# A change to a kernel

A Trainium2 kernel in raw Bass. Each change is traced through the code before it is run; then its result is given, and at the end why.

## The inputs

From the reference program:

~~~python
kernel_name = 'mk_adj_resnorm_d2_adj_r2_572d19'
_drawn_inputs = setup_inputs
def setup_inputs(seed: int=0):
    np.random.seed(seed)
    _w = jnp.asarray
    def _rec_inputs():
        import jax
        import jax.numpy as jnp
        _gk = jax.random.key(seed)
        x = -0.0002928 + 1 * jax.random.normal(jax.random.fold_in(_gk, 1), (8192, 128), jnp.float32)
        _a = jax.random.bernoulli(jax.random.fold_in(_gk, 2), 0.00195312, (8192, 8192))
        _a = jnp.logical_or(_a, jnp.swapaxes(_a, -1, -2))
        _a = jnp.logical_or(_a, jnp.eye(8192, dtype=bool))
        adj = _a.astype(jnp.int32)
        return (x, adj)
    x, adj = _rec_inputs()
    def _L0_gnn_setup():
        import jax, jax.numpy as jnp
        import numpy as np
        N = 8192
        F_IN = 128
        F_OUT = 128
        key = jax.random.key(seed)
        k1, k2, k3 = jax.random.split(key, 3)
        x = jax.random.normal(k1, (N, F_IN), dtype=jnp.float32)
        adj = jax.random.randint(k2, (N, N), 0, 2, dtype=jnp.int32)
        stdv = np.sqrt(6.0 / (2 * F_IN + F_OUT)).astype(np.float32)
        weight = jax.random.uniform(k3, (2 * F_IN, F_OUT), dtype=jnp.float32, minval=-stdv, maxval=stdv)
        bias = jnp.zeros((F_OUT,), dtype=jnp.float32)
        return {'x': x, 'adj': adj, 'weight': weight, 'bias': bias}
    _L0_gnn_all = _L0_gnn_setup()
    _L0_gnn_in = {k: v for k, v in _L0_gnn_all.items() if k in ('weight', 'bias')}
    del _L0_gnn_all
    def _L1_gnn_setup():
        import jax, jax.numpy as jnp
        import numpy as np
        N, IN_DIM, OUT_DIM = (4096, 128, 128)
        key = jax.random.key(seed)
        k1, k2, k3, k4 = jax.random.split(key, 4)
        x = jax.random.normal(k1, (N, IN_DIM), dtype=jnp.float32)
        adj = jax.random.randint(k2, (N, N), 0, 2, dtype=jnp.int32)
        W = jax.random.normal(k3, (OUT_DIM, IN_DIM), dtype=jnp.float32) / np.sqrt(IN_DIM)
        a = jax.random.normal(k4, (2 * OUT_DIM,), dtype=jnp.float32) / np.sqrt(2 * OUT_DIM)
        return {'x': x, 'adj': adj, 'W': W, 'a': a}
    _L1_gnn_all = _L1_gnn_setup()
    _L1_gnn_in = {k: v for k, v in _L1_gnn_all.items() if k in ('W', 'a')}
    del _L1_gnn_all
    return {'x': x, 'adj': adj, 'L0_gnn_weight': _L0_gnn_in['weight'], 'L0_gnn_bias': _L0_gnn_in['bias'], 'L1_gnn_W': _L1_gnn_in['W'], 'L1_gnn_a': _L1_gnn_in['a']}
def setup_inputs(seed=0):
    import zlib
    import numpy as np
    out = dict(_drawn_inputs(seed))
    spreads = {'L0_gnn_bias': (0.0, 0.1)}
    factors = {}
    for name, (base, spread) in spreads.items():
        noise = np.random.default_rng([zlib.crc32(name.encode()), seed]).standard_normal(out[name].shape)
        drawn = base * np.exp(spread * noise) if base else spread * noise
        out[name] = jnp.asarray(drawn.astype(out[name].dtype))
    for name, factor in factors.items():
        out[name] = (out[name] * factor).astype(out[name].dtype)
    return out
~~~

## The kernel

This version passes the check below. Parts that the changes do not touch are left out, as marked.

~~~python
import itertools
import math
from contextlib import ExitStack
import concourse.bass as bass
from concourse import mybir
def bass_two_graph_layers(
    nc: bass.Bass,
    x: bass.AP,
    adj: bass.AP,
    w0: bass.AP,
    b0: bass.AP,
    w1: bass.AP,
    a1: bass.AP,
    out: bass.AP,
):
    fp32, fp16, fp8 = mybir.dt.float32, mybir.dt.float16, mybir.dt.float8e4
    i32, u32 = mybir.dt.int32, mybir.dt.uint32
    ALU, ACT, AX = mybir.AluOpType, mybir.ActivationFunctionType, mybir.AxisListType
    N, F = x.shape
    P = 128
    QUAD = 32
    NQ = P // QUAD
    BYTES = 4
    JQ = N // NQ
    NB = JQ // (QUAD * BYTES)
    NBLK = NB * BYTES
    TILES = N // P
    GROUP = 4
    GROUPS = TILES // GROUP
    TW = NB * P
    SLOTS = 6
    CHECKS = 2
    QUARTERS = 4
    QBLK = NBLK // QUARTERS
    KEPT_F = F - 1
    COUNT = KEPT_F
    HCOLS = F
    GCOLS = F + 1
    XCOLS = 2 * F + 8
    LO = F
    FIRST_INLINE = 3
    EARLY = FIRST_INLINE * GROUP
    CATCH = 12
    CAUGHT = [2, 3, 4]
    CTILES = GROUP * len(CAUGHT)
    CWORDS = P * max(CAUGHT)
    def bands_of(g):
        return g - 1 if g >= FIRST_INLINE else 0
    def done_of(g):
        return bands_of(g) if g >= FIRST_INLINE else CAUGHT[g]
    XSCALE = 4096.0
    X_MAX, X_MIN = 15.0, 2.0 ** -14
    W_SHIFT = 8.0 * math.log(2.0)
    E_ABOVE = 3.0 * math.log(2.0)
    W_CAP = W_SHIFT + E_ABOVE + 0.01
    E_BELOW = 7.0
    W_NORM2 = 7.0
    EPS = 1e-5
    EDGE = [128.0, 128.0, 192.0, 144.0]
    KEPT_BIT = [4, 6, 2, 0]
    KEPT = [1 << bit for bit in KEPT_BIT]
    FOREIGN = 0x8A
    UNPACKED_BIT, UNPACKED = 4, 2.0 ** -5
    BIT_SCALE = [UNPACKED / edge for edge in EDGE]
    PAIRS = GROUPS // 2 - 1
    def every_byte(b):
        return b * 0x01010101
# ... lines 68 to 77 left out
    VERDICT = 8
    order_of = {g: j for j, g in enumerate(loads)}
    def last_turn(j):
        return turn_of[GROUP * loads[j] + GROUP - 1]
    def store_of(g):
        return g // 2 if g < 2 * PAIRS else g - PAIRS
    def stored_bit(g, c):
        return KEPT_BIT[c] + (g % 2 if g < 2 * PAIRS else 0)
    STORES = store_of(GROUPS - 1) + 1
    KEEP_UNTIL = {1: 8, 0: 12}
    store_order = [2, 3, 1, 4, 5, 0, 6, 7, 8]
    stored_at = {n: place for place, n in enumerate(store_order)}
    packed_dram = nc.dram_tensor("packed_adj", (STORES, P, TW), u32, kind="Internal").ap()
    part_dram = nc.dram_tensor("partial_sums", (GROUPS, P, GROUP * HCOLS), fp32, kind="Internal").ap()
    h_dram = nc.dram_tensor("g_h_rows", (N, GCOLS), fp32, kind="Internal").ap()
    x1_dram = nc.dram_tensor("g_x1_rows", (N, F), fp32, kind="Internal").ap()
    e_dram = nc.dram_tensor("g_e_row", (TILES, P), fp32, kind="Internal").ap()
    adj_chunks = adj.rearrange("i (a j) -> (i a) j", a=NQ)
    RUN = 2 * BYTES
    x_quarters = x.rearrange("(a s b w c) f -> s a w b (c f)", a=NQ, s=QUARTERS, b=NBLK // QUARTERS // RUN, w=QUAD, c=RUN)
# ... lines 98 to 107 left out
    with ctx:
        def sb(name, shape, dt):
            return ctx.enter_context(nc.sbuf_tensor(name, shape, dt))
        def ps(name):
            return ctx.enter_context(nc.psum_tensor(name, [P, 512], fp32))
        def sem(name):
            return ctx.enter_context(nc.semaphore(name))
# ... lines 115 to 129 left out
        c_lo = sb("caught_lo", [P, HCOLS], fp32)
# ... lines 131 to 154 left out
        verdict = sb("verdict", [1, 4], fp32)
        flag = sb("flag", [1, 1], i32)
        shift = sb("shift", [P, 1], fp32)
        top_row = sb("top_row", [P, 1], fp32)
        adj_flat = adj_in[:, :, :].rearrange("p s j -> p (s j)")
        packed_in = adj_flat[:, 0:4 * TW].bitcast(u32).rearrange("p (s w) -> p s w", s=4)
        part_in = adj_flat[:, 4 * TW:4 * TW + 5 * GROUP * HCOLS].bitcast(fp32).rearrange("p (s n) -> p s n", s=5)
        y_out = edges[:, :, :, :].rearrange("p h r j -> p (h r j)").bitcast(fp32)\
            .rearrange("p (s c f) -> p s c f", s=4, c=GROUP)
        weighted_rows = parts1[:, :, 0:2 * HCOLS]
        words_of_turn = [edgesT[:, 0, :], edgesT[:, 1, :], packed[:, 1, :], packed[:, 0, :]]
        def late_blocks(first, last):
            return parts1[:, first:last, :].rearrange("p n f -> p (n f)").bitcast(u32)
        words_of_pair = [late_blocks(48, 64)[:, 0:TW], late_blocks(32, 48)[:, 0:TW]] + [packed[:, 1, :]] * (PAIRS - 2)
        CBLOCK = 20
# ... lines 170 to 172 left out
        c_words = late[:, 0:ends[0]].rearrange("p (k w) -> p k w", k=2)
        c_part = late[:, ends[0]:ends[1]].bitcast(fp32).rearrange("p (c f) -> p c f", c=GROUP)
# ... lines 175 to 187 left out
        ps_catT = ps("ps_catT")
        ps_y = ps("ps_y")
        ps_x1T = ps("ps_x1T")
        ps_h = ps("ps_h")
        ps_small = ps("ps_small")
        sums = [ps_agg[0], ps_agg[1], ps_part, ps_y]
        ps_caught = ps_small
        xT = x_all
        ps_xT = [ps_catT, ps_x1T]
        ps_u = [ps_y, ps_h]
        ps_v = [ps_y, ps_part]
        g_banks = [ps_agg[1], ps_small]
        s_xfirst = sem("x_first_words_landed")
# ... lines 201 to 223 left out
        s_joined = sem("pair_joined")
# ... lines 225 to 266 left out
        s_cunp = sem("caught_words_unpacked")
        s_csum = sem("caught_summed")
        s_clo = sem("caught_lo_copied")
        s_ckept = sem("caught_kept")
        s_cst = sem("caught_stored")
        s_pkld = [sem(f"packed_landed{s}") for s in range(5)]
        s_partld = [sem(f"partial_landed{s}") for s in range(5)]
        s_unp = sem("unpacked")
        s_sum1 = sem("sum1_done")
        s_padd = sem("partial_added")
        s_sum1r = sem("sum1_read")
        s_rden = sem("rdenominator_made")
        s_z1 = sem("z1_made")
        s_z1last = sem("last_feature1_made")
# ... lines 281 to 313 left out
        def wait(eng, semaphore, count):
            if not isinstance(count, int) or count > 0:
                eng.wait_ge(semaphore, count)
        def wait_apart(eng, *waits):
            waits = [(semaphore, count if isinstance(count, int) else eng.to_reg(count)) for semaphore, count in waits]
            eng.wait_ge(s_fill, 1)
            for semaphore, count in waits:
                wait(eng, semaphore, count)
        def on(t, lag):
            return 0 <= t - lag < TILES
        def catching(t):
            return 0 <= t - CATCH < CTILES
        def inline(t):
            return EARLY <= t < TILES
        FIRST_AFTER = [8, 10, 12, 14]
        WARM = [6, 8]
        def v_groups(t):
            return [2 * t, 2 * t + 1] if 2 * t < GROUPS else []
        def contract(eng, bank, words, moving, blocks, first, last):
            rows = words.bitcast(fp8).rearrange("p (b i c) -> p b c i", i=P, c=BYTES)
            cols = moving.shape[2]
            for n in blocks:
                done = eng.matmul(bank[:, 0:cols], rows[:, n // BYTES, n % BYTES, :], moving[:, n, :],
                                  start=(n == first), stop=(n == last))
            return done
        def general_loop(eng, step):
            for layer in range(2):
                step(layer, 0)
                with eng.Fori(1, TILES) as t:
                    step(layer, t)
        def g_before(eng, layer, t):
            if layer == 0:
                wait(eng, g_hc, t)
            elif isinstance(t, int):
                eng.wait_ge(g_hc, TILES)
            else:
                eng.wait_ge(g_out, t)
        def exponents_at(g):
            return GROUP * g + 7 if g > 0 else 9
        def weighted_at(g):
            return exponents_at(g) + 1
        ALL_STORED = [16 * NQ * sum(1 for j in range(GROUPS - 1) if j % 4 == s) for s in range(4)]
        def load_first_words(eng, a):
            eng.dma_start(x_all[QUAD * a:QUAD * (a + 1), 0:RUN, :].rearrange("p c f -> p (c f)"),
                          x_quarters[0, a][:, 0, :]).then_inc(s_xfirst, 16)
        def load_x(eng, s, a, landed):
            first = 1 if s == 0 else 0
            eng.dma_start(x_all[QUAD * a:QUAD * (a + 1), QBLK * s + RUN * first:QBLK * (s + 1), :]
                          .rearrange("p (b c) f -> p b (c f)", c=RUN), x_quarters[s, a][:, first:, :])\
                .then_inc(landed, 16)
        def store_last_rows(eng, a):
            j = GROUPS - 1
            eng.dma_start(out_groups[loads[j]][a, :, GROUP - 1, :],
                          y_out[QUAD * a:QUAD * (a + 1), j % 4, GROUP - 1, :]).then_inc(s_outl, 16)
        @block.sync
        def _(sp):
# ... lines 370 to 376 left out
            def store_words(n):
                if n < PAIRS:
                    source, words = words_of_pair[n], slice(bands_of(2 * n) * P, TW)
                    sp.wait_ge(s_joined, n + 1)
                else:
                    g = n + PAIRS
                    source, words = packed[:, g % 2, :], slice(bands_of(g) * P, TW)
                    sp.wait_ge(s_pack, GROUP * (g + 1))
                wait(sp, s_pkst, 16 * stored_at[n])
                sp.dma_start(packed_dram[n][:, words], source[:, words]).then_inc(s_pkst, 16)
            def store_partial(g):
                sp.wait_ge(s_partk, GROUP * (g + 1) - EARLY)
                wait(sp, s_partst, 16 * (g - FIRST_INLINE))
                sp.dma_start(part_dram[g], partial[:, g % 2, :, :].rearrange("p c f -> p (c f)")).then_inc(s_partst, 16)
            def store_caught(k):
                sp.wait_ge(s_ckept, GROUP * (k + 1))
                sp.dma_start(part_dram[k], c_part[:, :, :].rearrange("p c f -> p (c f)")).then_inc(s_cst, 16)
            for g in range(GROUPS - 1):
                if g >= FIRST_INLINE:
                    store_partial(g)
                if g >= 2 * PAIRS or g % 2 == 1 and store_of(g) not in KEEP_UNTIL:
                    store_words(store_of(g))
                for n in KEEP_UNTIL:
                    if g == KEEP_UNTIL[n] - 1:
                        store_words(n)
                if 0 <= g - CATCH // GROUP < len(CAUGHT):
                    store_caught(g - CATCH // GROUP)
            sp.wait_ge(s_pkst, 16 * (STORES - 1))
            sp.wait_ge(s_check, CHECKS * (GROUPS - 1))
            words0 = slice(done_of(0) * P, TW)
            sp.dma_start(packed[:, 0, words0], packed_dram[store_of(0)][:, words0])\
                .then_inc(s_pkld[4], 16)
            store_words(STORES - 1)
            store_partial(GROUPS - 1)
            def load_group(j):
                g, s = loads[j], (j - 1) % 4
                words = slice(done_of(g) * P, TW)
                sp.wait_ge(s_pkst, 16 * (stored_at[store_of(g)] + 1))
                sp.dma_start(packed_in[:, s, words], packed_dram[store_of(g)][:, words]).then_inc(s_pkld[s], 16)
                if g >= FIRST_INLINE:
                    sp.wait_ge(s_partst, 16 * (g - FIRST_INLINE + 1))
                sp.dma_start(part_in[:, s, :], part_dram[g]).then_inc(s_partld[s], 16)
            def store_rows(j):
                sp.wait_ge(s_out, last_turn(j) + 1)
                for a in range(NQ):
                    sp.dma_start(out_groups[loads[j]][a], y_out[QUAD * a:QUAD * (a + 1), j % 4, :, :])\
                        .then_inc(s_outst[j % 4], 16)
            sp.wait_ge(s_conv, NQ * TILES)
            sp.wait_ge(s_cst, 16 * len(CAUGHT))
            sp.dma_start(part_in[:, 4, :], part_dram[0]).then_inc(s_partld[4], 16)
            for j in range(1, 5):
                load_group(j)
            store_rows(0)
            for j in range(1, GROUPS - 1, 2):
                if j + 4 < GROUPS:
# ... lines 432 to 453 left out
            with sp.Else():
                def step(layer, t):
# ... lines 456 to 464 left out
                    sp.dma_start(g_adj, adj_tiles[t]).then_inc(g_landed, 16)
                    sp.dma_start(g_x, (x_tiles if layer == 0 else x1_tiles)[t]).then_inc(g_xrow, 16)
                general_loop(sp, step)
        @block.scalar
        def _(act):
# ... lines 470 to 477 left out
            def copy_even_xT(j):
                act.wait_ge(s_xT, j + 1)
                act.activation(xT[:, GROUP * j:GROUP * (j + 1), :].rearrange("p c i -> p (c i)"), ps_xT[0][:, :],
                               ACT.Copy).then_inc(s_xTc[0], 1)
            def split_u(j):
                act.wait_ge(s_u, j + 1)
                act.activation(parts0[:, GROUP * j:GROUP * (j + 1), 0:KEPT_F],
                               ps_u[j % 2][:, :].rearrange("p (c f) -> p c f", c=GROUP)[:, :, 0:KEPT_F], ACT.Copy,
                               scale=XSCALE)\
                    .then_inc(s_hi0, 1)
            def convert(t, r):
                m = NQ * t + r
                act.wait_ge(s_adj[m % SLOTS], 16 * (m // SLOTS + 1))
                wait(act, s_tr, m - NQ + 1)
                act.activation(edges[:, r // 2, r % 2, :], adj_in[:, m % SLOTS, :], ACT.Copy,
                               scale=EDGE[t % GROUP], saturate=False).then_inc(s_conv, 1)
            def copy_x1T(t):
                act.wait_ge(s_x1T, t + 1)
                wait(act, s_h, t)
                act.activation(x1T[:, :], ps_x1T[:, 0:P], ACT.Copy).then_inc(s_x1Tc, 1)
            def copy_h(t):
                act.wait_ge(s_h, t + 1)
                wait(act, s_lo1, t // GROUP - 1)
                act.activation(h_row[:, t // GROUP % 2, t % GROUP, :], ps_h[:, 0:HCOLS], ACT.Copy).then_inc(s_hc, 1)
            def deviation(t):
                act.wait_ge(s_stats, t + 1)
                wait(act, s_rstd, t)
                act.activation(std[:, 0:1], mean_var[:, 0, 1:2], ACT.Sqrt, bias=eps[:, :]).then_inc(s_std, 1)
            def weights(g):
                e = h_row[:, g % 2, :, COUNT]
                act.wait_ge(s_exponent, g + 1)
                act.activation(e, e, ACT.Exp).then_inc(s_w, 1)
            def weighted_hi(g):
                act.wait_ge(s_wh, g + 1)
                if GROUP * g == CBLOCK:
                    act.wait_ge(s_cst, 16 * len(CAUGHT))
                for n in KEEP_UNTIL:
                    if g == KEEP_UNTIL[n]:
                        act.wait_ge(s_pkst, 16 * (stored_at[n] + 1))
                act.activation(parts1[:, GROUP * g:GROUP * (g + 1), 0:HCOLS], h_row[:, g % 2, :, :], ACT.Copy)\
                    .then_inc(s_hi1, 1)
            for j in range(GROUPS + 1):
# ... lines 520 to 525 left out
            act.wait_ge(s_w1T, 1)
            act.activation(w1T[:, 0:F + 1], ps_small[:, 0:F + 1], ACT.Copy).then_inc(s_w1Tc, 1)
            for t in range(TILES + 3):
                if on(t + 1, 0):
# ... lines 530 to 560 left out
            with act.Else():
                def step(layer, t):
# ... lines 563 to 566 left out
                    for c in range(NBLK // 4):
                        act.wait_ge(g_T, NBLK // 4 * u + c + 1)
                        wait(act, g_used, NBLK // 4 * u + c - 1)
                        act.activation(g_blockT[:, c % 2, :], g_banks[c % 2][:, :], ACT.Copy).then_inc(g_Tc, 1)
                    if layer == 0:
                        act.wait_ge(g_catT, t + 1)
                        act.activation(catT[:, :], ps_catT[:, 0:2 * P], ACT.Copy).then_inc(g_catTc, 1)
                    act.wait_ge(g_stats, u + 1)
                    act.activation(std[:, 0:1], mean_var[:, 0, 1:2], ACT.Sqrt, bias=eps[:, :]).then_inc(g_std, 1)
# ... lines 576 to 583 left out
        def _(pe):
# ... lines 585 to 596 left out
            def dense(j):
                pe.wait_ge(s_xTc[j % 2], j // 2 + 1)
                wait(pe, s_lo0, j - 1)
                for c in range(GROUP):
                    last = pe.matmul(ps_u[j % 2][:, c * F:(c + 1) * F], xT[:, GROUP * j + c, :], w0_agg[:, :],
                                     start=True, stop=True)
                last.then_inc(s_u, 1)
            def dense_self(j):
                if j == 0:
                    pe.wait_ge(s_self, 1)
                wait(pe, s_vkept, j - 1)
                for c in range(GROUP):
                    last = pe.matmul(ps_v[j % 2][:, c * F:(c + 1) * F], xT[:, GROUP * j + c, :], w0_self[:, :],
                                     start=True, stop=True)
                last.then_inc(s_v, 1)
# ... lines 612 to 622 left out
            pe.transpose(ps_small[:, 0:P], w1_sb[:, :], ident[:, :])
            pe.matmul(ps_small[:, F:F + 1], w1_sb[:, :], a2_sb[:, :], start=True, stop=True).then_inc(s_w1T, 1)
            def first_layer(t):
                pe.wait_ge(s_tr, NQ * (t + 1))
                wait(pe, s_z, t - 1)
                if t == 0:
                    pe.wait_ge(s_lo0, GROUPS)
                contract(pe, ps_agg[t % 2], edgesT[:, t % 2, :], parts0[:, :, 0:LO + KEPT_F],
                         range(NBLK), 0, NBLK - 1).then_inc(s_agg, 1)
            def transpose_x1(t):
                pe.wait_ge(s_x1, t + 1)
                wait(pe, s_x1Tc, t)
                pe.transpose(ps_x1T[:, 0:P], x_all[:, t, :], ident[:, :]).then_inc(s_x1T, 1)
            def hidden(t):
                if t == 0:
                    pe.wait_ge(s_w1c, 2)
                pe.wait_ge(s_x1Tc, t + 1)
                wait(pe, s_hc, t)
                pe.matmul(ps_h[:, 0:HCOLS], x1T[:, :], w1_cols[:, :], start=True, stop=True).then_inc(s_h, 1)
            def second_layer_inline(t):
                bands = bands_of(t // GROUP)
                if t == EARLY:
                    pe.wait_ge(s_vkept, GROUPS)
                pe.wait_ge(s_lo1, bands)
                wait(pe, s_partk, t - EARLY)
                contract(pe, ps_part, edgesT[:, t % 2, :], weighted_rows, range(0, bands * GROUP), 0, bands * GROUP - 1)\
                    .then_inc(s_part, 1)
            def caught(i):
                blocks = GROUP * CAUGHT[i // GROUP]
                if i == 0:
                    pe.wait_ge(s_shift, 1)
                pe.wait_ge(s_cunp, i + 1)
                wait(pe, s_ckept, i)
                contract(pe, ps_caught, c_words[:, i % 2, :], weighted_rows, range(blocks), 0, blocks - 1).then_inc(s_csum, 1)
            def second_layer(u, blocks):
                first = GROUP * done_of(turns[u] // GROUP)
                last = contract(pe, sums[u % 4], words_of_turn[u % 4], weighted_rows, blocks, first, NBLK - 1)
                if blocks[-1] == NBLK - 1:
                    last.then_inc(s_sum1, 1)
            for t in range(TILES):
# ... lines 663 to 665 left out
                if on(t, 3):
                    hidden(t - 3)
                for j in v_groups(t):
                    dense_self(j)
                if inline(t):
                    second_layer_inline(t)
                if catching(t):
                    caught(t - CATCH)
                if t == 7:
                    pe.wait_ge(s_max0, 1)
                    pe.transpose(ps_small[0:1, 0:P], gate[:, 7:8], ident[:, :]).then_inc(s_max0T, 1)
                if t == 8:
                    pe.wait_ge(s_neg, 1)
                    pe.matmul(ps_small[:, 0:1], ones[0:1, :], verdict[0:1, 2:3], start=True, stop=True)\
                        .then_inc(s_bc, 1)
            FIRST = GROUP * done_of(0)
            READY = GROUP * (GROUPS - 2)
# ... lines 683 to 720 left out
            with pe.Else():
                pe.wait_ge(s_sum1r, TILES)
                def step(layer, t):
# ... lines 724 to 728 left out
                    def blocks_product(c):
                        pe.wait_ge(g_Tc, NBLK // 4 * u + c + 1)
                        for b in range(4):
                            n = 4 * c + b
                            last = pe.matmul(ps_agg[0][:, 0:GCOLS], g_blockT[:, c % 2, b * P:(b + 1) * P],
                                             g_mat[:, n, :], start=(n == 0), stop=(n == NBLK - 1))
                        last.then_inc(g_used, 1)
                    for c in range(NBLK // 4):
                        wait(pe, g_Tc, NBLK // 4 * u + c - 1)
                        for b in range(4):
                            n = 4 * c + b
# ... lines 740 to 745 left out
                    if layer == 0:
                        pe.wait_ge(g_agg, t + 1)
                        pe.wait_ge(g_xrow, 16 * (t + 1))
                        pe.transpose(ps_catT[:, 0:P], agg[:, :], ident[:, :])
                        pe.transpose(ps_catT[:, P:2 * P], g_x, ident[:, :]).then_inc(g_catT, 1)
                        pe.wait_ge(g_catTc, t + 1)
                        pe.matmul(ps_y[:, 0:F], catT[:, 0:P], w0_sb[:, 0, :], start=True, stop=False)
# ... lines 753 to 761 left out
        def _(dve):
            def centre(out, values, place, width):
                total = feature_sum[:, place:place + 1].to_broadcast([P, width])
                return dve.scalar_tensor_tensor(out, total, -1.0 / F, values, ALU.mult, ALU.add)
# ... lines 766 to 776 left out
            def copy_odd_xT(j):
                dve.wait_ge(s_xT, j + 1)
                dve.tensor_copy(xT[:, GROUP * j:GROUP * (j + 1), :].rearrange("p c i -> p (c i)"), ps_xT[1][:, :])\
                    .then_inc(s_xTc[1], 1)
            def split_u_lo(j):
                blk = slice(GROUP * j, GROUP * (j + 1))
                dve.wait_ge(s_hi0, j + 1)
                dve.scalar_tensor_tensor(parts0[:, blk, LO:LO + KEPT_F],
                                         ps_u[j % 2][:, :].rearrange("p (c f) -> p c f", c=GROUP)[:, :, 0:KEPT_F],
                                         XSCALE, parts0[:, blk, 0:KEPT_F], ALU.mult, ALU.subtract).then_inc(s_lo0, 1)
            def keep_v(j):
                dve.wait_ge(s_v, j + 1)
                if j == 0:
                    dve.wait_ge(s_bias, 16)
                    dve.tensor_reduce(feature_sum[:, 2:3], bias[:, :], AX.X, ALU.add).then_inc(s_bsum, 1)
                    dve.wait_ge(s_bsum, 1)
                    centre(bias[:, :], bias[:, :], 2, F).then_inc(s_bsum, 1)
                    dve.wait_ge(s_bsum, 2)
                dve.tensor_tensor(x_all[:, GROUP * j:GROUP * (j + 1), :],
                                  ps_v[j % 2][:, :].rearrange("p (c f) -> p c f", c=GROUP),
                                  bias[:, :].rearrange("p (o f) -> p o f", o=1).to_broadcast([P, GROUP, F]),
                                  ALU.add).then_inc(s_vkept, 1)
            def w_norm():
                dve.wait_ge(s_const1, 16 * 2)
                dve.tensor_tensor(z[:, 0, :], w1_sb[:, :], w1_sb[:, :], ALU.mult).then_inc(s_norm, 1)
                dve.wait_ge(s_norm, 1)
                dve.tensor_reduce(gate[:, 6:7], z[:, 0, :], AX.X, ALU.add).then_inc(s_norm, 1)
            def w1_columns():
                dve.wait_ge(s_w1Tc, 1)
                dve.tensor_reduce(feature_sum[:, 3:4], w1T[:, 0:F], AX.X, ALU.add).then_inc(s_w1c, 1)
                dve.tensor_copy(w1_cols[:, COUNT:COUNT + 1], w1T[:, F:F + 1])
                dve.wait_ge(s_w1c, 1)
                centre(w1_cols[:, 0:KEPT_F], w1T[:, 0:KEPT_F], 3, KEPT_F).then_inc(s_w1c, 1)
            def transpose(t, r):
                dve.wait_ge(s_conv, NQ * t + r + 1)
                wait(dve, s_agg, t - 1)
                if inline(t - 2):
                    dve.wait_ge(s_part, t - 2 - EARLY + 1)
                src = edges[:, r // 2, r % 2, :].bitcast(u32).rearrange("p (g q h) -> p g h q", q=QUAD, h=2)
                dst = edgesT[:, t % 2, :].rearrange("p (b r i) -> p r b i", b=NB, r=NQ)
                dve.transpose(dst[:, r].rearrange("p (g h) i -> p g h i", h=2), src).then_inc(s_tr, 1)
            def pack(t):
                g, c = t // GROUP, t % GROUP
                dve.wait_ge(s_tr, NQ * (t + 1))
                bits, word = edgesT[:, t % 2, :], packed[:, g % 2, :]
                if c == 0:
                    if g % 2 == 0 or g // 2 - 1 in KEEP_UNTIL:
                        wait(dve, s_joined, g // 2)
                    elif g > 1:
                        dve.wait_ge(s_pkst, 16 * (stored_at[g // 2 - 1] + 1))
                    dve.tensor_single_scalar(word, bits, every_byte(KEPT[c] | FOREIGN), ALU.bitwise_and)\
                        .then_inc(s_pack, 1)
                else:
                    dve.wait_ge(s_pack, t)
                    dve.scalar_tensor_tensor(word, bits, every_byte(KEPT[c] | FOREIGN), word, ALU.bitwise_and,
                                             ALU.bitwise_or).then_inc(s_pack, 1)
            def check(g, part):
                width = TW // CHECKS
                dve.wait_ge(s_pack, GROUP * (g + 1))
                wait(dve, s_check, CHECKS * g + part)
                dve.scalar_tensor_tensor(stray[:, :], packed[:, g % 2, part * width:(part + 1) * width],
                                         every_byte(FOREIGN), stray[:, :],
                                         ALU.bitwise_and, ALU.bitwise_or).then_inc(s_check, 1)
            def join(p):
                words = slice(bands_of(2 * p) * P, TW)
                dve.wait_ge(s_pack, 2 * GROUP * (p + 1))
                dve.wait_ge(s_check, 2 * CHECKS * (p + 1))
                dve.scalar_tensor_tensor(words_of_pair[p][:, words], packed[:, 1, words], 1, packed[:, 0, words],
                                         ALU.logical_shift_left, ALU.bitwise_or).then_inc(s_joined, 1)
            def degree(t):
                dve.wait_ge(s_agg, t + 1)
                wait(dve, s_z, t)
                dve.reciprocal(rcount[:, :], ps_agg[t % 2][:, COUNT:COUNT + 1]).then_inc(s_rdeg, 1)
            def residual_lo(t):
                dve.wait_ge(s_rdeg, t + 1)
                if t % GROUP == 0:
                    dve.wait_ge(s_vkept, t // GROUP + 1)
                dve.scalar_tensor_tensor(agg_lo[:, 0:KEPT_F], ps_agg[t % 2][:, LO:LO + KEPT_F], rcount[:, :],
                                         x_all[:, t, 0:KEPT_F], ALU.mult, ALU.add).then_inc(s_aglo, 1)
            def residual(t):
                dve.wait_ge(s_aglo, t + 1)
                if t == 0:
                    dve.wait_ge(s_norm, 2)
                wait(dve, s_x1, t - 1)
                dve.scalar_tensor_tensor(z[:, t % 2, 0:KEPT_F], ps_agg[t % 2][:, 0:KEPT_F], rcount[:, :],
                                         agg_lo[:, 0:KEPT_F], ALU.mult, ALU.add).then_inc(s_z, 1)
            def last_feature(t):
                dve.wait_ge(s_z, t + 1)
                dve.tensor_reduce(z[:, t % 2, KEPT_F:F], z[:, t % 2, 0:KEPT_F], AX.X, ALU.add, negate=True)\
                    .then_inc(s_zlast, 1)
            def moments(t):
                dve.wait_ge(s_zlast, t + 1)
                dve.bn_stats(stats[:, 0, :], z[:, t % 2, :]).then_inc(s_bn, 1)
            def moments_joined(t):
                wait_apart(dve, (s_bn, t + 1))
                dve.bn_aggr(mean_var[:, 0, :], stats[:, 0, :]).then_inc(s_stats, 1)
            def normed(t):
                dve.wait_ge(s_std, t + 1)
                dve.reciprocal(rstd[:, 0:1], std[:, 0:1]).then_inc(s_rstd, 1)
                dve.wait_ge(s_rstd, t + 1)
                dve.tensor_scalar(x_all[:, t, :], z[:, t % 2, :], mean_var[:, 0, 0:1], rstd[:, 0:1],
                                  ALU.subtract, ALU.mult).then_inc(s_x1, 1)
            def keep_partial(t):
# ... lines 880 to 885 left out
                if c == 0:
                    wait(dve, s_partst, 16 * (g - FIRST_INLINE - 1))
                dve.scalar_tensor_tensor(partial[:, g % 2, c, :], ps_part[:, 0:HCOLS], BIT_SCALE[c], part_lo[:, :],
                                         ALU.mult, ALU.add).then_inc(s_partk, 1)
            def exponents(g):
                e = h_row[:, g % 2, :, COUNT]
                dve.wait_ge(s_hc, GROUP * (g + 1))
                dve.wait_ge(s_shift, 1)
                dve.tensor_copy(e_all[:, GROUP * g:GROUP * (g + 1)], e).then_inc(s_e, 1)
                dve.wait_ge(s_e, g + 1)
                dve.tensor_scalar(e, e, shift[:, :], W_CAP, ALU.add, ALU.min).then_inc(s_exponent, 1)
            def weighted(g):
                rows = h_row[:, g % 2, :, 0:KEPT_F]
                dve.wait_ge(s_w, g + 1)
                dve.tensor_tensor(rows, rows, h_row[:, g % 2, :, COUNT:F].to_broadcast([P, GROUP, KEPT_F]), ALU.mult)\
                    .then_inc(s_wh, 1)
            def weighted_lo(g):
                blk = slice(GROUP * g, GROUP * (g + 1))
                dve.wait_ge(s_hi1, g + 1)
                dve.tensor_tensor(parts1[:, blk, LO:LO + HCOLS], h_row[:, g % 2, :, :], parts1[:, blk, 0:HCOLS],
                                  ALU.subtract).then_inc(s_lo1, 1)
            def first_max():
                dve.wait_ge(s_hc, GROUP)
                dve.tensor_reduce(gate[:, 7:8], h_row[:, 0, :, COUNT], AX.X, ALU.max).then_inc(s_max0, 1)
            def first_shift():
                dve.wait_ge(s_max0T, 1)
                dve.tensor_reduce(top[0:1, 3:4], ps_small[0:1, 0:P], AX.X, ALU.max).then_inc(s_top0, 1)
                dve.wait_ge(s_top0, 1)
                dve.tensor_scalar(verdict[0:1, 2:3], top[0:1, 3:4], -1.0, W_SHIFT, ALU.mult, ALU.add)\
                    .then_inc(s_neg, 1)
            def keep_shift():
                dve.wait_ge(s_bc, 1)
                dve.tensor_copy(shift[:, :], ps_small[:, 0:1]).then_inc(s_shift, 1)
            def extremes(s):
                blk = slice(QBLK * s, QBLK * (s + 1))
                dve.tensor_reduce(x_big[:, blk], parts0[:, blk, 0:KEPT_F], AX.X, ALU.max, apply_absolute_value=True)\
                    .then_inc(s_xbig, 1)
            odd_groups = range(1, 2 * PAIRS, 2)
            def step(t):
# ... lines 925 to 948 left out
                    keep_partial(t - 1)
                joins = GROUP <= t < 2 * GROUP * PAIRS + GROUP and t % (2 * GROUP) == 0
                if on(t, 0) and not joins:
                    if t % (2 * GROUP) == 1 and t > 1:
                        pack(t - 1)
                    pack(t)
                if catching(t):
                    unpack_caught(t - CATCH)
                if catching(t - 1):
                    keep_caught(t - 1 - CATCH)
                if t // GROUP in odd_groups and t % GROUP == GROUP - 1:
                    check(t // GROUP, 0)
                if on(t, 1) and (t - 1) % GROUP == GROUP - 1 and (t - 1) // GROUP not in odd_groups:
                    check((t - 1) // GROUP, 0)
                if on(t, 2) and (t - 2) % GROUP == GROUP - 1 and (t - 2) // GROUP not in odd_groups:
                    check((t - 2) // GROUP, 1)
                if joins:
                    check(t // GROUP - 1, 1)
                    join(t // (2 * GROUP) - 1)
                if t > 1:
                    for j in v_groups(t - 1):
                        keep_v(j)
                if t == 0:
                    w_norm()
                    w1_columns()
                if t in (40, 44, 48, 52):
# ... lines 975 to 982 left out
                if t == 8:
                    first_shift()
            def one_tile(words, source, g, c):
                up, mask = UNPACKED_BIT - stored_bit(g, c), every_byte(1 << UNPACKED_BIT)
                if up == 0:
                    return dve.tensor_single_scalar(words, source, mask, ALU.bitwise_and)
                return dve.tensor_scalar(words, source, abs(up), mask,
                                         ALU.logical_shift_left if up > 0 else ALU.logical_shift_right, ALU.bitwise_and)
            def unpack_caught(i):
                k, c = i // GROUP, i % GROUP
                words = slice(0, P * CAUGHT[k])
                if c == 0:
                    dve.wait_ge(s_joined, store_of(k) + 1)
                wait(dve, s_csum, i - 1)
                one_tile(c_words[:, i % 2, words], words_of_pair[store_of(k)][:, words], k, c).then_inc(s_cunp, 1)
            def keep_caught(i):
                dve.wait_ge(s_csum, i + 1)
                wait(dve, s_ckept, i)
                if i % GROUP == 0:
                    wait(dve, s_cst, 16 * (i // GROUP))
                dve.tensor_copy(c_lo[:, :], ps_caught[:, LO:LO + HCOLS]).then_inc(s_clo, 1)
                dve.wait_ge(s_clo, i + 1)
                dve.tensor_tensor(c_part[:, i % GROUP, :], ps_caught[:, 0:HCOLS], c_lo[:, :], ALU.add)\
                    .then_inc(s_ckept, 1)
            def unpack(u):
                g, c = turns[u] // GROUP, turns[u] % GROUP
                j = order_of[g]
                words = slice(done_of(g) * P, TW)
                if j == 0:
                    source = packed[:, 0, :]
                    if c == 0:
                        dve.wait_ge(s_pkld[4], 16)
                else:
                    source = packed_in[:, (j - 1) % 4, :]
                    if c == 0:
                        dve.wait_ge(s_pkld[(j - 1) % 4], 16 * ((j - 1) // 4 + 1))
                if u == 0:
                    dve.wait_ge(s_agg, TILES - 1)
                    dve.wait_ge(s_part, TILES - 1 - EARLY)
                elif u == 1:
                    dve.wait_ge(s_agg, TILES)
                    dve.wait_ge(s_part, TILES - EARLY)
                elif u == 2:
                    dve.wait_ge(s_pkst, 16 * STORES)
                    dve.wait_ge(s_check, CHECKS * GROUPS)
                elif u == 3:
                    dve.wait_ge(s_unp, 3)
                else:
                    dve.wait_ge(s_sum1, u - 3)
                one_tile(words_of_turn[u % 4][:, words], source[:, words], g, c).then_inc(s_unp, 1)
            def sum_rows(u):
                t = turns[u]
                g, c = t // GROUP, t % GROUP
                bank = sums[u % 4]
                wait(dve, s_z1, u)
                s = part_slot(order_of[g])
                if c == 0:
                    dve.wait_ge(s_partld[s], 16 * partials_in_slot(order_of[g]))
                dve.wait_ge(s_sum1, u + 1)
                dve.tensor_tensor(zsum[:, :], bank[:, LO:LO + HCOLS], part_in[:, s, c * HCOLS:(c + 1) * HCOLS],
                                  ALU.add).then_inc(s_padd, 1)
                dve.wait_ge(s_padd, u + 1)
                dve.tensor_tensor(zsum[:, :], bank[:, 0:HCOLS], zsum[:, :], ALU.add).then_inc(s_sum1r, 1)
            def denominator(u):
                dve.wait_ge(s_sum1r, u + 1)
                dve.reciprocal(rcount[:, :], zsum[:, COUNT:COUNT + 1]).then_inc(s_rden, 1)
            def attended(u):
                dve.wait_ge(s_rden, u + 1)
                wait(dve, s_out, u - 1)
                dve.scalar_tensor_tensor(z[:, u % 2, 0:KEPT_F], zsum[:, 0:KEPT_F], rcount[:, :],
                                         x_all[:, turns[u], 0:KEPT_F], ALU.mult, ALU.add).then_inc(s_z1, 1)
            def last_feature1(u):
                dve.wait_ge(s_z1, u + 1)
                dve.tensor_reduce(z[:, u % 2, KEPT_F:F], z[:, u % 2, 0:KEPT_F], AX.X, ALU.add, negate=True)\
                    .then_inc(s_z1last, 1)
            def moments1(u):
                dve.wait_ge(s_z1last, u + 1)
                dve.bn_stats(stats[:, u % 2, :], z[:, u % 2, :]).then_inc(s_bn1, 1)
            def moments1_joined(u):
                wait_apart(dve, (s_bn1, u + 1))
                dve.bn_aggr(mean_var[:, u % 2, :], stats[:, u % 2, :]).then_inc(s_st1, 1)
            def scale1(u):
                s = u % 2
                dve.wait_ge(s_std1, u + 1)
                dve.reciprocal(rstd[:, s:s + 1], std[:, s:s + 1]).then_inc(s_rstd1, 1)
            def rows_out(u):
                g, c = turns[u] // GROUP, turns[u] % GROUP
                j = order_of[g]
                dve.wait_ge(s_rstd1, u + 1)
                if c == 0:
                    wait(dve, s_outst[j % 4], 16 * NQ * (j // 4))
                dve.tensor_scalar(y_out[:, j % 4, c, :], z[:, u % 2, :], mean_var[:, u % 2, 0:1],
                                  rstd[:, u % 2:u % 2 + 1], ALU.subtract, ALU.mult).then_inc(s_out, 1)
            def part_slot(j):
                return (j - 1) % 4 if j > 0 else 4
            def partials_in_slot(j):
                return sum(1 for i in range(j + 1) if part_slot(i) == part_slot(j))
# ... lines 1080 to 1096 left out
            def judge():
                dve.wait_ge(s_redT, 1)
                dve.tensor_reduce(top[0:1, 0:3], ps_small[0:1, 0:3 * P].rearrange("o (c p) -> o c p", p=P), AX.X,
                                  ALU.max).then_inc(s_top, 1)
                dve.wait_ge(s_top, 1)
                dve.tensor_scalar(verdict[0:1, 0:1], top[0:1, 0:1], top[0:1, 3:4], E_ABOVE, ALU.subtract, ALU.is_le)
# ... lines 1103 to 1107 left out
                dve.wait_ge(s_vord, 2)
                dve.tensor_scalar(flag[0:1, :], verdict[0:1, 3:4], 1.0, None, ALU.add).then_inc(s_flag, 1)
            for j in range(GROUPS + 1):
                if j < GROUPS and j % 2 == 1:
# ... lines 1112 to 1157 left out
                    def link(ins):
                        n[0] += 1
                        ins.then_inc(g_chain[layer], 1)
                        wait_apart(dve, (g_chain[layer], steps * t + n[0]))
# ... lines 1162 to 1217 left out
            def load(t, r):
                m = NQ * t + r
                first_row = JQ * r + QUAD * RUN * (t // RUN) + t % RUN
                wait(pool, s_conv, m - SLOTS + 1)
                pool.indirect_dma_start(adj_in[:, m % SLOTS, :], None, adj_chunks,
                                        bass.IndirectOffsetOnAxis(chunk[:, 0:1], 0),
                                        element_offset=first_row * N).then_inc(s_adj[m % SLOTS], 16)
# ... lines 1225 to 1245 left out
_INS = ['x', 'adj', 'L0_gnn_weight', 'L0_gnn_bias', 'L1_gnn_W', 'L1_gnn_a']
def kernel(**inputs):
# ... lines 1248 to 1253 left out
    for name in _INS:
        a = _np.ascontiguousarray(inputs[name])
        arrays[f"in_{name}_dram"] = a
        args.append(nc.dram_tensor(f"in_{name}_dram", a.shape, _mybir.dt.from_np(a.dtype), kind="ExternalInput").ap())
    out_shape = inputs['x'].shape
    args.append(nc.dram_tensor("out_0_dram", out_shape, _mybir.dt.float32, kind="ExternalOutput").ap())
# ... lines 1260 to 1263 left out
~~~

## The check

Each version is built for the chip and then run in the instruction-level simulator with its race detector on. The run must end, and the outputs must be finite and agree with the reference within bounds. A version can fail by a data race, a semaphore race, a deadlock, NaN or inf, wrong values, a read of memory that it has not written, or a refusal by the build. The simulator fills memory that was never written with NaN and refuses most reads of bytes that still belong to an earlier tile.

## Change 1, to the kernel above

~~~diff
--- before.py
+++ after.py
@@ -40,10 +40,13 @@
     LO = F
     FIRST_INLINE = 3
     EARLY = FIRST_INLINE * GROUP
-    CATCH = 12
-    CAUGHT = [2, 3, 4]
-    CTILES = GROUP * len(CAUGHT)
-    CWORDS = P * max(CAUGHT)
+    ROUNDS = [(0, 0, 2, 12, 2), (1, 0, 2, 14, 2), (2, 0, 3, 16, 1), (0, 2, 2, 20, 1), (1, 2, 3, 24, 1)]
+    CAUGHT = [max(first + bands for g, first, bands, at, by in ROUNDS if g == k) for k in range(FIRST_INLINE)]
+    CWORDS = P * max(bands for g, first, bands, at, by in ROUNDS)
+    SECOND = [k for k in range(len(ROUNDS)) if ROUNDS[k][1] > 0]
+    def caught_at(t):
+        return [(GROUP * k + c, k, c) for k, (g, first, bands, at, by) in enumerate(ROUNDS) for c in range(GROUP)
+                if t == at + c // by]
     def bands_of(g):
         return g - 1 if g >= FIRST_INLINE else 0
     def done_of(g):
@@ -88,7 +91,7 @@
     store_order = [2, 3, 1, 4, 5, 0, 6, 7, 8]
     stored_at = {n: place for place, n in enumerate(store_order)}
     packed_dram = nc.dram_tensor("packed_adj", (STORES, P, TW), u32, kind="Internal").ap()
-    part_dram = nc.dram_tensor("partial_sums", (GROUPS, P, GROUP * HCOLS), fp32, kind="Internal").ap()
+    part_dram = nc.dram_tensor("partial_sums", (GROUPS + len(SECOND), P, GROUP * HCOLS), fp32, kind="Internal").ap()
     h_dram = nc.dram_tensor("g_h_rows", (N, GCOLS), fp32, kind="Internal").ap()
     x1_dram = nc.dram_tensor("g_x1_rows", (N, F), fp32, kind="Internal").ap()
     e_dram = nc.dram_tensor("g_e_row", (TILES, P), fp32, kind="Internal").ap()
@@ -158,7 +161,7 @@
         top_row = sb("top_row", [P, 1], fp32)
         adj_flat = adj_in[:, :, :].rearrange("p s j -> p (s j)")
         packed_in = adj_flat[:, 0:4 * TW].bitcast(u32).rearrange("p (s w) -> p s w", s=4)
-        part_in = adj_flat[:, 4 * TW:4 * TW + 5 * GROUP * HCOLS].bitcast(fp32).rearrange("p (s n) -> p s n", s=5)
+        part_in = adj_flat[:, 4 * TW:4 * TW + 7 * GROUP * HCOLS].bitcast(fp32).rearrange("p (s n) -> p s n", s=7)
         y_out = edges[:, :, :, :].rearrange("p h r j -> p (h r j)").bitcast(fp32)\
             .rearrange("p (s c f) -> p s c f", s=4, c=GROUP)
         weighted_rows = parts1[:, :, 0:2 * HCOLS]
@@ -191,7 +194,7 @@
         ps_h = ps("ps_h")
         ps_small = ps("ps_small")
         sums = [ps_agg[0], ps_agg[1], ps_part, ps_y]
-        ps_caught = ps_small
+        ps_caught = [ps_small, ps_catT]
         xT = x_all
         ps_xT = [ps_catT, ps_x1T]
         ps_u = [ps_y, ps_h]
@@ -271,6 +274,8 @@
         s_cst = sem("caught_stored")
         s_pkld = [sem(f"packed_landed{s}") for s in range(5)]
         s_partld = [sem(f"partial_landed{s}") for s in range(5)]
+        s_partld2 = [sem(f"partial_of_second_round_landed{g}") for g in range(len(SECOND))]
+        s_pjoin = sem("rounds_added")
         s_unp = sem("unpacked")
         s_sum1 = sem("sum1_done")
         s_padd = sem("partial_added")
@@ -321,8 +326,8 @@
                 wait(eng, semaphore, count)
         def on(t, lag):
             return 0 <= t - lag < TILES
-        def catching(t):
-            return 0 <= t - CATCH < CTILES
+        def round_home(k):
+            return GROUPS + SECOND.index(k) if k in SECOND else ROUNDS[k][0]
         def inline(t):
             return EARLY <= t < TILES
         FIRST_AFTER = [8, 10, 12, 14]
@@ -390,17 +395,25 @@
                 sp.dma_start(part_dram[g], partial[:, g % 2, :, :].rearrange("p c f -> p (c f)")).then_inc(s_partst, 16)
             def store_caught(k):
                 sp.wait_ge(s_ckept, GROUP * (k + 1))
-                sp.dma_start(part_dram[k], c_part[:, :, :].rearrange("p c f -> p (c f)")).then_inc(s_cst, 16)
+                wait(sp, s_cst, 16 * k)
+                sp.dma_start(part_dram[round_home(k)], c_part[:, :, :].rearrange("p c f -> p (c f)")).then_inc(s_cst, 16)
+            def kept_at(k):
+                g, first, bands, at, by = ROUNDS[k]
+                return at + (GROUP - 1) // by + 1
             for g in range(GROUPS - 1):
+                for k in range(len(ROUNDS)):
+                    if GROUP * g < kept_at(k) < GROUP * (g + 1):
+                        store_caught(k)
                 if g >= FIRST_INLINE:
                     store_partial(g)
                 if g >= 2 * PAIRS or g % 2 == 1 and store_of(g) not in KEEP_UNTIL:
                     store_words(store_of(g))
                 for n in KEEP_UNTIL:
-                    if g == KEEP_UNTIL[n] - 1:
+                    if g == KEEP_UNTIL[n]:
                         store_words(n)
-                if 0 <= g - CATCH // GROUP < len(CAUGHT):
-                    store_caught(g - CATCH // GROUP)
+                for k in range(len(ROUNDS)):
+                    if kept_at(k) == GROUP * (g + 1):
+                        store_caught(k)
             sp.wait_ge(s_pkst, 16 * (STORES - 1))
             sp.wait_ge(s_check, CHECKS * (GROUPS - 1))
             words0 = slice(done_of(0) * P, TW)
@@ -422,7 +435,9 @@
                     sp.dma_start(out_groups[loads[j]][a], y_out[QUAD * a:QUAD * (a + 1), j % 4, :, :])\
                         .then_inc(s_outst[j % 4], 16)
             sp.wait_ge(s_conv, NQ * TILES)
-            sp.wait_ge(s_cst, 16 * len(CAUGHT))
+            sp.wait_ge(s_cst, 16 * len(ROUNDS))
+            for i, k in enumerate(SECOND):
+                sp.dma_start(part_in[:, 5 + i, :], part_dram[round_home(k)]).then_inc(s_partld2[i], 16)
             sp.dma_start(part_in[:, 4, :], part_dram[0]).then_inc(s_partld[4], 16)
             for j in range(1, 5):
                 load_group(j)
@@ -510,7 +525,7 @@
             def weighted_hi(g):
                 act.wait_ge(s_wh, g + 1)
                 if GROUP * g == CBLOCK:
-                    act.wait_ge(s_cst, 16 * len(CAUGHT))
+                    act.wait_ge(s_cst, 16 * len(ROUNDS))
                 for n in KEEP_UNTIL:
                     if g == KEEP_UNTIL[n]:
                         act.wait_ge(s_pkst, 16 * (stored_at[n] + 1))
@@ -647,13 +662,15 @@
                 wait(pe, s_partk, t - EARLY)
                 contract(pe, ps_part, edgesT[:, t % 2, :], weighted_rows, range(0, bands * GROUP), 0, bands * GROUP - 1)\
                     .then_inc(s_part, 1)
-            def caught(i):
-                blocks = GROUP * CAUGHT[i // GROUP]
+            def caught(i, k):
+                g, first, bands, at, by = ROUNDS[k]
+                blocks = range(GROUP * bands)
                 if i == 0:
                     pe.wait_ge(s_shift, 1)
                 pe.wait_ge(s_cunp, i + 1)
-                wait(pe, s_ckept, i)
-                contract(pe, ps_caught, c_words[:, i % 2, :], weighted_rows, range(blocks), 0, blocks - 1).then_inc(s_csum, 1)
+                wait(pe, s_ckept, i - 1)
+                contract(pe, ps_caught[i % 2], c_words[:, i % 2, :], weighted_rows[:, GROUP * first:NBLK, :],
+                         blocks, 0, blocks[-1]).then_inc(s_csum, 1)
             def second_layer(u, blocks):
                 first = GROUP * done_of(turns[u] // GROUP)
                 last = contract(pe, sums[u % 4], words_of_turn[u % 4], weighted_rows, blocks, first, NBLK - 1)
@@ -669,8 +686,8 @@
                     dense_self(j)
                 if inline(t):
                     second_layer_inline(t)
-                if catching(t):
-                    caught(t - CATCH)
+                for i, k, c in caught_at(t):
+                    caught(i, k)
                 if t == 7:
                     pe.wait_ge(s_max0, 1)
                     pe.transpose(ps_small[0:1, 0:P], gate[:, 7:8], ident[:, :]).then_inc(s_max0T, 1)
@@ -952,10 +969,10 @@
                     if t % (2 * GROUP) == 1 and t > 1:
                         pack(t - 1)
                     pack(t)
-                if catching(t):
-                    unpack_caught(t - CATCH)
-                if catching(t - 1):
-                    keep_caught(t - 1 - CATCH)
+                for i, k, c in caught_at(t):
+                    unpack_caught(i, k, c)
+                for i, k, c in caught_at(t - 1):
+                    keep_caught(i, k)
                 if t // GROUP in odd_groups and t % GROUP == GROUP - 1:
                     check(t // GROUP, 0)
                 if on(t, 1) and (t - 1) % GROUP == GROUP - 1 and (t - 1) // GROUP not in odd_groups:
@@ -988,21 +1005,21 @@
                     return dve.tensor_single_scalar(words, source, mask, ALU.bitwise_and)
                 return dve.tensor_scalar(words, source, abs(up), mask,
                                          ALU.logical_shift_left if up > 0 else ALU.logical_shift_right, ALU.bitwise_and)
-            def unpack_caught(i):
-                k, c = i // GROUP, i % GROUP
-                words = slice(0, P * CAUGHT[k])
+            def unpack_caught(i, k, c):
+                g, first, bands, at, by = ROUNDS[k]
+                source = words_of_pair[store_of(g)][:, P * first:P * (first + bands)]
                 if c == 0:
-                    dve.wait_ge(s_joined, store_of(k) + 1)
+                    dve.wait_ge(s_joined, store_of(g) + 1)
                 wait(dve, s_csum, i - 1)
-                one_tile(c_words[:, i % 2, words], words_of_pair[store_of(k)][:, words], k, c).then_inc(s_cunp, 1)
-            def keep_caught(i):
+                one_tile(c_words[:, i % 2, 0:P * bands], source, g, c).then_inc(s_cunp, 1)
+            def keep_caught(i, k):
                 dve.wait_ge(s_csum, i + 1)
                 wait(dve, s_ckept, i)
                 if i % GROUP == 0:
-                    wait(dve, s_cst, 16 * (i // GROUP))
-                dve.tensor_copy(c_lo[:, :], ps_caught[:, LO:LO + HCOLS]).then_inc(s_clo, 1)
+                    wait(dve, s_cst, 16 * k)
+                dve.tensor_copy(c_lo[:, :], ps_caught[i % 2][:, LO:LO + HCOLS]).then_inc(s_clo, 1)
                 dve.wait_ge(s_clo, i + 1)
-                dve.tensor_tensor(c_part[:, i % GROUP, :], ps_caught[:, 0:HCOLS], c_lo[:, :], ALU.add)\
+                dve.tensor_tensor(c_part[:, i % GROUP, :], ps_caught[i % 2][:, 0:HCOLS], c_lo[:, :], ALU.add)\
                     .then_inc(s_ckept, 1)
             def unpack(u):
                 g, c = turns[u] // GROUP, turns[u] % GROUP
@@ -1038,6 +1055,12 @@
                 s = part_slot(order_of[g])
                 if c == 0:
                     dve.wait_ge(s_partld[s], 16 * partials_in_slot(order_of[g]))
+                for i, k in enumerate(SECOND):
+                    if c == 0 and g == ROUNDS[k][0]:
+                        dve.wait_ge(s_partld2[i], 16)
+                        dve.tensor_tensor(part_in[:, s, :], part_in[:, s, :], part_in[:, 5 + i, :], ALU.add)\
+                            .then_inc(s_pjoin, 1)
+                        dve.wait_ge(s_pjoin, i + 1)
                 dve.wait_ge(s_sum1, u + 1)
                 dve.tensor_tensor(zsum[:, :], bank[:, LO:LO + HCOLS], part_in[:, s, c * HCOLS:(c + 1) * HCOLS],
                                   ALU.add).then_inc(s_padd, 1)
~~~

### Trace

1. The diff in order.
 - Constants: `CATCH`, `CTILES` and fixed `CAUGHT` go. `ROUNDS` (five rounds), derived `CAUGHT`, `CWORDS`, `SECOND` and `caught_at` come in.
 - `part_dram` grows by `len(SECOND)` rows.
 - `part_in` goes from 5 to 7 slots over `adj_flat`.
 - `ps_caught` becomes two banks, `ps_small` and `ps_catT`.
 - New semaphores: `s_partld2` (one per second round) and `s_pjoin`.
 - `catching` goes and `round_home` comes in.
 - sp: `store_caught` uses `round_home` and waits on `s_cst`; `kept_at` decides its place; kept words are stored one group later; two loads are added.
 - act: `weighted_hi` waits for `16 * len(ROUNDS)`.
 - pe: `caught(i, k)` has per-round blocks, a shifted moving operand and alternating banks.
 - dve: `unpack_caught`, `keep_caught` and their calls follow `caught_at`; `sum_rows` adds second-round partials.

2. Constants. GROUPS = 16, NB = 16, NBLK = 64, TW = 2048, PAIRS = 7.
 - `CAUGHT`: group 0 gives max(2, 4) = 4, group 1 gives max(2, 5) = 5, group 2 gives 3. `SECOND` = [3, 4]. `CWORDS` = 384.
 - The early groups must now cover what `done_of` says: group 0 bands 0-1 and 2-3, group 1 bands 0-1 and 2-4, group 2 bands 0-2. Each is covered once.
 - `caught_at`: t=12 gives i=0,1; t=13 gives 2,3; t=14 gives 4,5; t=15 gives 6,7; t=16..19 give 8..11; t=20..23 give 12..15; t=24..27 give 16..19. The order of i is increasing, so the counts on `s_cunp`, `s_csum` and `s_ckept` line up.

3. Space. `part_in` ends at 8192 + 7*512 = 11776 of 6*2048 = 12288 words, if `adj_in` holds 6 slots of 2048. Its loads follow `s_conv >= NQ * TILES`. The caught words shrink from 2*512 to 2*384, so they take less of `late`.

4. Does PE read weighted rows before they exist? `caught` itself has no `s_lo1` wait, but `second_layer_inline(t)` precedes it on PE with `pe.wait_ge(s_lo1, bands)`. At t=12 bands is 2 and round 0 reads groups 0-1. At t=16 bands is 3 and round 2 reads 0-2. At t=20 bands is 4 and round 3 reads 2-3. At t=24 bands is 5 and round 4 reads 2-4. Covered in every case.

5. Do the two banks collide or get overwritten? `caught(i)` waits `s_ckept >= i-1`, so the keep of i-2, the previous user of bank i%2, is done. `c_words[i%2]` is rewritten after `s_csum >= i-1`, which is tile i-2 summed. `ps_small` was last read by `keep_shift`, covered by `pe.wait_ge(s_shift, 1)`. `ps_catT` was last used as `ps_xT[0]`, read by `copy_even_xT`, and `dense` waits on `s_xTc` for those copies. No collision found here.

6. Rounds 0 and 1 on DVE. Step 12: `unpack_caught(0,0,0)` waits `s_joined >= store_of(0)+1 = 1`. Who raises it? `join(t // (2*GROUP) - 1)` runs where `joins` holds; at t=8 that is `join(0)`, so the count is 1 and the wait passes. i=1 waits `s_csum >= 0`. Step 13 unpacks i=2,3, which need `s_csum` 1 and 2, supplied by PE at t=12; then it keeps 0 and 1. Step 14 unpacks 4,5 (`store_of(1)` = 0, the wait is again 1) and keeps 2,3. Step 15 unpacks 6,7 and keeps 4,5; keep 4 waits `s_cst >= 16`, and `kept_at(0)` = 14 puts `store_caught(0)` at the head of sp's g=3, needing `s_ckept` 4 from step 14. This all moves.

7. Round 2 on DVE, step 16. `caught_at(16)` gives (8, 2, 0). `unpack_caught(8, 2, 0)` has g=2, `store_of(2)` = 1 and c=0, so it executes `dve.wait_ge(s_joined, store_of(g) + 1)`, that is `s_joined >= 2`. Which instruction makes it 2? `join(1)`. `joins` at t=16: 4 <= 16 < 60 and 16 % 8 == 0, true, so `join(16//8 - 1)` = `join(1)` is issued in this same step 16.

8. Order within step 16. The printed body is: `keep_partial`; the pack branch (skipped, as `joins` is true); `for i, k, c in caught_at(t): unpack_caught(i, k, c)`; the keeps; the checks; only then `if joins: check(t // GROUP - 1, 1); join(...)`. So the wait for `s_joined >= 2` stands ahead of `join(1)` on one instruction stream. Each engine has its own single stream, and VectorE is strict FIFO, as the Trainium skill says of the engine queues; nothing behind a blocked wait can be issued to overtake it.

9. Could another increment satisfy the wait? `s_joined` is raised once per `join`, and `store_words(n)` waits for `n + 1`, which fits one join per pair in order. `join(1)` needs `s_pack >= 16` and `s_check >= 8`; pack(15) is issued in step 15, and `check(3, 1)` stands just before `join(1)` in step 16, so no earlier complete join of pair 1 fits. Part of `step` is left out, but a join hidden there would double the count, since the printed branch issues p = 1 itself. The old code had i=8 at t = 12 + 8 = 20, four steps after the join; round 2's start of 16 removes that gap.

10. Who follows? With DVE held, PE's `caught(8)` waits `s_cunp >= 9` for ever. Sp's g=3 tail, `store_caught(1)`, needs `s_ckept >= 8`, which comes from keeps 6,7 in step 16, also behind the held wait. Act runs out of `s_tr`. No engine other than DVE can raise `s_joined`.

11. Remaining places. The later keep stores preserve the order 2,3,1,4,5,0,6,7,8: g=8 stores 1 before g=9 stores 4, and g=12 stores 0 before g=13 stores 6. `weighted_hi(5)` waits for 80 on `s_cst`, with its last store after step 28; whether a left-out placement of `weighted_lo(5)` precedes the keep in step 28 is not visible. In `sum_rows` the addition is SBUF to SBUF on VectorE, followed by a `s_pjoin` wait; whether group 0's turn comes before group 1's rests on `loads`, which is left out. Neither is reached before step 16.

12. Weighing. The self-wait in DVE step 16 holds on every schedule, and no earlier fault was found in steps 12 to 15. The forecast is that the run stops with VectorE waiting for `s_joined >= 2`, an increment that only its own later `join(1)` gives.

Verdict before the run: it deadlocks (chance of passing: 3 in 100).

### Result

The version deadlocked.

~~~text
DeadlockException: Deadlock detected!
simulate(): machine quiescent with 6 timeline(s) still parked — deadlock:
  Core 0: DVE waits for an instruction of its own.
  The program has branches, so an instruction said to be still to come may never run.
  Core 0: DVE is stuck at I-13188 (EventSemaphore, just before kernel.py:1005): pair_joined (Sem135) is 1 and must be >= 2. DVE I-13205 (TensorScalarPtr, kernel.py:861) would add 1, but comes 11 instructions after this wait, on the same engine; 5 more instructions would add to it.
  Core 0: PE is stuck at I-3971 (EventSemaphore, just before kernel.py:341): weighted_lo_made (Sem173) is 2 and must be >= 3. DVE I-13207 (TensorTensor, kernel.py:922) would add 1, but comes 12 instructions after I-13188, where DVE is stuck; 13 more instructions would add to it.
  Core 0: SP is stuck at I-69 (EventSemaphore, just before kernel.py:399): caught_kept (Sem182) is 6 and must be >= 8. DVE I-13194 (TensorTensor, kernel.py:1022) would add 1, but comes 4 instructions after I-13188, where DVE is stuck; 13 more instructions would add to it.
  Core 0: ACT is stuck at I-776 (Activation, kernel.py:507): quarter_transposed (Sem132) is 68 and must be >= 69. DVE I-13215 (StreamTranspose, kernel.py:834) would add 1, but comes 16 instructions after I-13188, where DVE is stuck; 187 more instructions would add to it.
  Core 0: PL is stuck at I-17641 (RegisterMove, just before kernel.py:1245): quarter_converted (Sem131) is 72 and must be >= 73. ACT I-776 (Activation, kernel.py:507) would add 1, but ACT is stuck at it; 183 more instructions would add to it.
~~~

## Trying a fix

Steps 7 and 8 found this fault: DVE holds `pair_joined` at 1 before `unpack_caught(8, 2, 0)`, needing 2, while `join(1)` follows 11 instructions later. A repair must issue that join first; moving the `joins` branch ahead keeps every planned round.

~~~diff
--- before.py
+++ after.py
@@ -970,4 +970,7 @@
                         pack(t - 1)
                     pack(t)
+                if joins:
+                    check(t // GROUP - 1, 1)
+                    join(t // (2 * GROUP) - 1)
                 for i, k, c in caught_at(t):
                     unpack_caught(i, k, c)
@@ -980,7 +983,4 @@
                 if on(t, 2) and (t - 2) % GROUP == GROUP - 1 and (t - 2) // GROUP not in odd_groups:
                     check((t - 2) // GROUP, 1)
-                if joins:
-                    check(t // GROUP - 1, 1)
-                    join(t // (2 * GROUP) - 1)
                 if t > 1:
                     for j in v_groups(t - 1):
~~~

`join(1)` needs only `pack(15)` and `check(3, 0)`, both in step 15, and the `check(3, 1)` moved with it, so the wait for 2 can pass. Other join steps keep their check counts. The remaining risk lies later: `weighted_hi(5)` waits for 80 on `s_cst`, whose last store needs step 28, and the joined partials rest on left-out turns. Both probably fit, so a pass is likely. Chance of passing: 82 in 100.

The patched version passed the check.

The run confirms, in the simulator alone as the patched version was not run on a chip, that issuing `join(1)` ahead of the unpack cures the fault; the wait stays. The patch keeps all five rounds. It gives up a little order: in step 24, `unpack_caught(16, 4, 0)` and `keep_caught(15, 3)`, which need no second join, now stand behind `join(2)`. Starting round 2 at 17 is another place to mend, not tried.

## Why change 1 failed

A wait cannot be met by a later instruction of the same stream; the code's order and the message show it. Before the change, `CATCH` = 12 put group 2's first unpack after the step that joins its pair, so the order within a step did not matter. The overview of the Trainium skill gives each engine one instruction stream of its own, so a chip would hang too (not run).

The trace in hindsight. The forecast was right. Steps 7 and 8 decided it. Step 10 is false in "PE's `caught(8)` waits `s_cunp >= 9` for ever": in PE's tile 16 `second_layer_inline(16)` comes first, `bands_of(4)` is 3, and PE stops at `s_lo1 >= 3` with 2. Its SP count of 8 matches the message. Step 3 assumed six slots of `adj_in`, whose allocation is left out, and step 9 inferred that the unprinted part of `step` has no join; the message's single increment so far and 5 beyond `join(1)` agree with one join for each of the 7 pairs. Step 11's doubts about `weighted_hi(5)` and the `s_pjoin` order are settled, for the simulator, by the patched version: it leaves `weighted_hi(5)` and `sum_rows` alone and moves only the last `check` and the `join` of a join step ahead of the caught loops.

To carry over. When work on an engine is moved to an earlier loop step, list each wait it carries and find the step that issues the matching increment. Where only the same engine makes that increment, it must come earlier in the engine's stream: in an earlier step or, if both fall in the same step, above the wait in the body.
